# A change to a kernel

A Trainium2 kernel in raw Bass. Each change is traced through the code before it is run; then its result is given, and at the end why.

## The inputs

From the reference program:

~~~python
kernel_name = 'mk_recurrent_d2_jaxref_r8_4ec2f4'
~~~

The reference program's inputs, by name, type and shape:

~~~text
L0_attn_x: float32 [16, 512, 128]
L0_attn_w_att_val: float32 [16, 8, 8]
L0_attn_wv_w: float32 [128, 128]
L0_attn_wv_b: float32 [128]
L0_attn_out_w: float32 [128, 128]
L0_attn_out_b: float32 [128]
L0_ffn_W1: float32 [8, 128, 512]
L0_ffn_W2: float32 [8, 512, 128]
L0_ffn_Wg: float32 [128, 8]
L0_ffn_bg: float32 [8]
L1_attn_wq: float32 [128, 128]
L1_attn_wk: float32 [128, 128]
L1_attn_wv: float32 [128, 128]
L1_attn_wgq: float32 [128, 64]
L1_attn_wgk: float32 [128, 64]
L1_attn_wgv: float32 [128, 64]
L1_attn_r_out_w: float32 [64, 128]
L1_attn_gate_local_w: float32 [16, 8]
L1_attn_gate_remote_w: float32 [16, 8]
L1_attn_w_out: float32 [128, 128]
L1_ffn_wqkv: float32 [2, 128, 1536]
L1_ffn_q_scale: float32 [2, 64]
L1_ffn_k_scale: float32 [2, 64]
L1_ffn_wo: float32 [2, 512, 128]
L1_ffn_ln_g: float32 [2, 128]
L1_ffn_ln_b: float32 [2, 128]
L1_ffn_w1: float32 [2, 128, 682]
L1_ffn_b1: float32 [2, 682]
L1_ffn_w2: float32 [2, 341, 128]
L1_ffn_b2: float32 [2, 128]
~~~

## The kernel

This version passes the check below. Parts that the changes do not touch are left out, as marked.

~~~python
import collections
from contextlib import ExitStack
import numpy as np
import concourse.bass as bass
from concourse import mybir
ALU = mybir.AluOpType
ACT = mybir.ActivationFunctionType
AX = mybir.AxisListType
F32 = mybir.dt.float32
BF16 = mybir.dt.bfloat16
I32 = mybir.dt.int32
P = 128
B, T, E = 16, 512, 128
NT = T // P
# ... lines 15 to 22 left out
WIN = 32
LH, NL = 8, 64
POOL = T // NL
FH, FD, FW = 8, 64, 64
INNER = FH * FD
# ... lines 28 to 32 left out
SPLIT = 3
# ... lines 34 to 37 left out
WBLOCKS = T // WIN
# ... lines 39 to 45 left out
H_TIMES = ((0, 30), (122.1, 195.9))
FEED = ((0, 180), (0, 296))
F_AT = {"sync": FEED, "gpsimd": FEED, "tensor": FEED, "scalar": FEED, "vector": FEED}
B_AT = 5
LAYER = 89
LAYER_AT = 1
FEED_AT = ((67, 1), (5.8, 0.25))
UNIT = 4.4
FINISH = 11.2
QKV = 8
HEAD_SCALE = float(D0) ** -0.5
QK_SCALE = 8.0
def shape_constants():
# ... lines 59 to 79 left out
    head = np.arange(P) // D0
# ... lines 81 to 100 left out
class Banks:
# ... lines 102 to 115 left out
    def brought(self, product, engine):
        return self.outs[product][engine]
# ... lines 118 to 130 left out
def in_order(*plans):
    at = [(float(np.interp(slot, *times)), i, n, (product, engines, emptied))
# ... lines 133 to 136 left out
    while any(h is not None for h in heads):
        n = min((h, i) for i, h in enumerate(heads) if h is not None)[1]
        heads[n] = next(streams[n], None)
def mixer_kernel(nc, x_in, att_w, wv0T, wv0_b, wo0T, wo0_b, W12, Wg, bg, wq, wk, wv, wgq, wgk, wgv,
# ... lines 141 to 143 left out
    with ctx:
# ... lines 145 to 147 left out
        def sem(name):
            sems.append(ctx.enter_context(nc.semaphore(name)))
            return sems[-1]
# ... lines 151 to 172 left out
        kq_a = sb("kq_a", [P, 2, T])
# ... lines 174 to 180 left out
        parts_a = prob_a[:, 0:3, :].rearrange("p a t -> p (a t)").bitcast(BF16).rearrange("p (w c t) -> p w c t", w=2, t=T)
# ... lines 182 to 206 left out
        ss, rn = sb("ss", [P, 2, 2 * FH]), sb("rn", [P, 2, 2 * FH])
# ... lines 208 to 216 left out
        qk_raw, sq = (take_area(4 * INNER).rearrange("p (b a n) -> p b a n", b=2, a=2) for _ in range(2))
        turned = prob_f[:].rearrange("p r t -> p (r t)").rearrange("p (a c n) -> p a c n", a=2, c=2)
# ... lines 219 to 230 left out
        def transposes(dst, src, n=E, inc=None):
            for t in range(NT):
                last = nc.tensor.transpose(dst[0:n, t * P:(t + 1) * P], src[:, t, :], ident[:])
            last.then_inc(inc, 1)
        def chain(eng, s):
            count = [0]
            def link(ins):
                count[0] += 1
                ins.then_inc(s, 1)
                eng.wait_ge(s, count[0])
            return link
        s_weights, s_setup, s_zeroed = sem("weights"), sem("setup"), sem("zeroed")
        m_early, m_filled, m_x = sem("m_early"), sem("m_filled"), [sem(f"m_x{c}") for c in range(4)]
        m_var, m_rstd, m_xn, m_dve = sem("m_var"), sem("m_rstd"), sem("m_xn"), sem("m_dve")
        m_tposed, m_tout, m_logits = sem("m_tposed"), sem("m_tout"), sem("m_logits")
        m_hot, m_ranks, m_pos, m_sorted = sem("m_hot"), sem("m_ranks"), sem("m_pos"), sem("m_sorted")
        m_w, m_xs, m_ys = ([sem(f"{n}{i}") for i in range(k)] for n, k in (("m_w", 3), ("m_xs", 4), ("m_ys", 2)))
        m_slotT, m_slotT_out, m_hid, m_gelu, m_y, m_y_out = (
            sem(n) for n in ("m_slotT", "m_slotT_out", "m_hid", "m_gelu", "m_y", "m_y_out"))
# ... lines 250 to 283 left out
        with nc.Block() as block:
            @block.sync
            def _(sp):
                for dst, src in ((ident[:], consts["ident"]), (Wg_s[:], Wg), (bg_s[:], bg.partition_broadcast(P)),
                                 (tri[:], consts["tri"]), (block_at[:], consts["block_at"]), (part_off[:], consts["part_off"]),
                                 (ones_sq[:], consts["ones_bf"][0:1, 0:P].rearrange("o n -> (o n)").partition_broadcast(P))):
                    sp.dma_start(dst, src).then_inc(m_early, 16)
# ... lines 291 to 296 left out
                for at in fills:
                    n = min(PR_F * T, SLOTS * E // P - at)
                    sp.dma_start(rows[:, at:at + n], zeros[:, 0:n]).then_inc(m_filled, 16)
# ... lines 300 to 314 left out
                for l in range(DEPTH):
                    loads += [(dst[:, l:l + 1], src[l, :].rearrange("(d o) -> d o", o=1)) for dst, src in ((lng_s, ln_g), (lnb_s, ln_b))]
# ... lines 317 to 324 left out
                for dst, src in loads:
                    sp.dma_start(dst, src).then_inc(s_weights, 16)
                sp.wait_ge(m_logits, B)
                sp.dma_start(rotary, consts["rotary"].rearrange("p (a t d) -> p a t d", a=4, d=FD)).then_inc(s_weights, 16)
# ... lines 329 to 366 left out
            def _(pe):
                pe.wait_ge(m_early, 16 * 7)
                def row_logits(r):
                    pe.wait_ge(m_tout, r + 1)
                    for t in range(NT):
                        n = NT * r + t
                        last = nc.tensor.matmul(banks[2][:, n * NX:(n + 1) * NX], kq_a[:, r % 2, t * P:(t + 1) * P], Wg_s[:],
# ... lines 374 to 428 left out
            def _(act):
                for r in range(B):
# ... lines 431 to 433 left out
                    nc.scalar.activation(kq_a[:, r % 2, :], banks[r % 2][:], ACT.Copy).then_inc(m_tout, 1)
# ... lines 435 to 442 left out
            def _(dve):
# ... lines 444 to 469 left out
                def normalise(c):
                    dve.wait_ge(m_rstd, c + 1)
                    for i in range(16):
                        x = x_tile(16 * c + i)
                        last = nc.vector.tensor_scalar(x, x, m_mv[:, c % 2, i, 0:1], m_rs[:, c % 2, 1, i:i + 1],
                                                       ALU.subtract, ALU.mult)
# ... lines 476 to 484 left out
                link(nc.vector.tensor_tensor(logit, by_expert(banks[2][:]), bg_s[:].unsqueeze(1).to_broadcast([P, TILES, NX]), ALU.add))
                link(nc.vector.tensor_reduce(out=m_max, in_=logit, op=ALU.max, axis=AX.X))
                link(nc.vector.tensor_tensor(first_e, logit, m_max.unsqueeze(2).to_broadcast([P, TILES, NX]), ALU.is_equal))
# ... lines 488 to 490 left out
                link(nc.vector.tensor_scalar(before_e, before_e, -1.0, 1.0, ALU.mult, ALU.add))
                link(nc.vector.tensor_tensor(hot, before_e, first_e, ALU.mult))
# ... lines 493 to 495 left out
                step, now = 1, 0
                while step < TILES:
                    nc.vector.tensor_copy(scan[1 - now][:, 0:step], scan[now][:, 0:step])
                    link(nc.vector.tensor_tensor(scan[1 - now][:, step:], scan[now][:, step:], scan[now][:, 0:TILES - step], ALU.add))
                    step, now = 2 * step, 1 - now
# ... lines 501 to 511 left out
                link(nc.vector.tensor_tensor(scan[1 - now], by_expert(banks[4][:]), m_base[:].unsqueeze(1).to_broadcast([P, TILES, NX]),
                                             ALU.subtract))
                link(nc.vector.tensor_tensor(place, place, scan[1 - now], ALU.subtract))
                link(nc.vector.tensor_tensor(place, place, hot, ALU.mult))
                link(nc.vector.tensor_reduce(out=m_posf, in_=place, op=ALU.add, axis=AX.X))
                nc.vector.tensor_copy(pos[:], m_posf).then_inc(m_pos, 1)
                link(nc.vector.tensor_tensor(m_cmp, block_at[:].unsqueeze(2).to_broadcast([P, NBLK, NX]),
                                             m_base[:].unsqueeze(1).to_broadcast([P, NBLK, NX]), ALU.is_ge))
                link(nc.vector.tensor_reduce(out=m_blocks[:], in_=m_cmp, op=ALU.add, axis=AX.X))
                link(nc.vector.tensor_scalar(m_blocks[:], m_blocks[:], float(P), part_off[:, 0:1], ALU.mult, ALU.add))
# ... lines 522 to 533 left out
                def rotary_tables(l, a):
                    s = qks[:, l, a, :].unsqueeze(1)
                    nc.vector.tensor_tensor(rotf[:, l, 2 * a], rotary[:, 2 * a], s.to_broadcast([P, NT, FD]), ALU.mult)
                    for lo in (0, FD // 2):
                        hi = FD // 2 - lo
                        nc.vector.tensor_tensor(
                            rotf[:, l, 2 * a + 1, :, hi:hi + 32], rotary[:, 2 * a + 1, :, lo:lo + 32],
                            s[:, :, hi:hi + 32].to_broadcast([P, NT, 32]), ALU.mult)
                for j in range(NBLK + 2):
                    if j < NBLK:
                        slots_out(j)
                    if j == 8:
                        dve.wait_ge(s_setup, 1)
                        blk = blocks[:].unsqueeze(2).to_broadcast([P, H0, D0])
                        nc.vector.tensor_tensor(attW[:].rearrange("p (h e) -> p h e", e=D0), blk,
                                                att_c[:].unsqueeze(1).to_broadcast([P, H0, D0]), ALU.mult)
                        for g in range(2):
                            nc.vector.tensor_scalar(gateW[:, g, :], blocks[:], gcol[:, g:g + 1], None, ALU.mult)
                    if j in range(10, 10 + 2 * DEPTH):
                        rotary_tables((j - 10) // 2, j % 2)
                    if j >= 2:
                        outputs_out(j - 2)
                for V in (V_f, V_s):
                    nc.vector.memset(V[:, :, :, FD:FD + 1], 1.0)
        def engine_sems(p):
            return {e: sem(f"{p}_emptied_by_{e}") for e in ("act", "dve")}
        a_x_in, a_xn, a_split, a_spill = (sem(n) for n in ("a_x_in", "a_xn", "a_split", "a_spill"))
        a_stack = [sem(f"a_stack{g}") for g in range(G)]
        a_mparts, a_mrow = sem("a_mparts"), [sem(f"a_mrow{g}") for g in range(G)]
        a_av, a_og, a_tanh, a_x1 = (sem(n) for n in ("a_av", "a_og", "a_tanh", "a_x1"))
        a_pos, a_y = sem("a_pos"), sem("a_y")
        a_filled, a_emptied = sem("a_filled"), engine_sems("a")
        h_emptied, h_mparts = engine_sems("h"), sem("h_mparts")
        a_dve_step = sem("a_dve_step")
        b_xn, b_pool, b_turned, b_prob, b_av, b_out, b_gate, b_mix = (
            sem(n) for n in ("b_xn", "b_pool", "b_turned", "b_prob", "b_av", "b_out", "b_gate", "b_mix"))
        f_xn_kept, f_x_kept, f_s_kept = sem("f_xn_kept"), sem("f_x_kept"), sem("f_s_kept")
        b_emptied = engine_sems("b")
        f_filled, f_emptied, y_emptied = sem("f_filled"), engine_sems("f"), engine_sems("y")
        f_dve_step = sem("f_dve_step")
        f_var, f_rstd = ([sem(f"{n}{l}") for l in range(DEPTH)] for n in ("f_var", "f_rstd"))
        a_var, a_rstd, b_var, b_rstd = sem("a_var"), sem("a_rstd"), sem("b_var"), sem("b_rstd")
        f_sq, f_root, f_rot, f_mparts = (sem(n) for n in ("f_sq", "f_root", "f_rot", "f_mparts"))
        f_wo, f_mid = sem("f_wo"), sem("f_mid")
        f_x, f_w2, f_bias = ([sem(f"{n}{l}") for l in range(DEPTH)] for n in ("f_x", "f_w2", "f_bias"))
        f_tanh, f_out, f_stored = sem("f_tanh"), sem("f_out"), sem("f_stored")
        first = [[("first", g, j, t) for j in range(4) for t in range(NT)] for g in range(G)]
        second = [[("second", g, k, j) for k in range(NT) for j in range(4)] for g in range(G)]
        plan_head = [(4.5, "xnT", ["act"]), (6, "xw", ["act"]), (6, "v", ["dve"])]
        plan_head += [(16 + 0.7 * n, f, ["dve"]) for n, f in enumerate(first[0])] + [(29, ("mT", 0), ["act"])]
        plan_a = []
        for g in range(G):
            for n in range(16):
                if g + 1 < G:
                    plan_a.append((A_GROUP[g] + 1.2 * n, first[g + 1][n], ["dve"]))
# ... lines 589 to 600 left out
        for l in range(DEPTH):
            s0, half = LAYER_AT + LAYER * l, (plan_x, plan_y)[l]
            for t in range(NT + 2):
                if t >= 2:
                    plan_x += [(s0 + QKV * (t - 2) + 10 + 0.2 * a, ("qkT", l, t - 2, a), ["act"]) for a in range(2)]
                if t < NT:
                    at = s0 + (3 * t if t < 2 else QKV * (t - 2) + 10.5)
                    plan_x += [(at + 0.3 * n, (product, l, t), ["act"]) for n, product in enumerate(("fq", "fk", "fv"))]
                if t >= 2:
                    plan_x += [(s0 + QKV * (t - 2) + 12, ("ffirst", l, t - 2, a), ["dve"]) for a in range(2)]
            plan_x += [(s0 + 39, ("fmT", l), ["act"])]
            for n in range(PAIRS + 2):
                at = s0 + 41 + UNIT * n
                if n < PAIRS:
                    plan_x += [(at, ("fsecond", l, n, a), ["act"]) for a in range(2)]
                if n >= 2:
                    plan_x += [(at + 1.2, ("foT", l, n - 2), ["act"])]
                if 0 < n <= PAIRS:
                    plan_x += [(at + 2 + 0.3 * h, ("fav", l, n - 1, h), ["dve"]) for h in range(2)]
# ... lines 620 to 624 left out
        def layernorm(at, link, src, dst, stats, mv, rs, inc, var, rstd, count):
            for t in range(NT):
                last = nc.vector.bn_stats(stats[:, t, :], src[:, t, :])
            link(last)
            yield at
            for t in range(NT):
                last = nc.vector.bn_aggr(mv[:, t, :], stats[:, t, :])
            link(last)
            nc.vector.tensor_scalar(rs[:, 0, :], mv[:, :, 1], EPS, None, ALU.add).then_inc(var, 1)
            yield at + 0.3
            nc.vector.wait_ge(rstd, count)
            for t in range(NT):
                last = nc.vector.tensor_scalar(dst[:, t, :], src[:, t, :], mv[:, t, 0:1], rs[:, 1, t:t + 1],
                                               ALU.subtract, ALU.mult)
            last.then_inc(inc, 1)
        def split(at, link, src, res, parts, inc):
            link(nc.vector.tensor_copy(parts[0], src))
            yield at + 0.1
            link(nc.vector.tensor_tensor(res, src, parts[0], ALU.subtract))
            yield at + 0.2
            link(nc.vector.tensor_copy(parts[1], res))
            yield at + 0.3
            link(nc.vector.tensor_tensor(res, res, parts[1], ALU.subtract))
            yield at + 0.4
            nc.vector.tensor_copy(parts[2], res).then_inc(inc, 1)
        def split_max(link, nmax, mhi, parts, inc):
            link(nc.vector.tensor_copy(mhi, nmax))
            nc.vector.tensor_copy(parts[0], mhi)
            nc.vector.tensor_tensor(parts[1], nmax, mhi, ALU.subtract).then_inc(inc, 1)
        def spill(sp, parts_q, parts_k, dq, dk, s):
            for c in range(2 * SPLIT - 1):
                sp.dma_start(dq[:, c], parts_q[:, c % SPLIT, :]).then_inc(s, 16)
                if c < SPLIT:
                    sp.dma_start(dk[:, c], parts_k[:, c, :]).then_inc(s, 16)
        SPILLED, STACKED = (3 * SPLIT - 1) * 16, 2 * SPLIT * 16
        def load_stack(sp, dq, dk, h, n, Qst, Kst, s):
            rows = SPLIT * D0
            q_rows, k_rows = (d[h:h + n].rearrange("h c d t -> (c d) h t") for d in (dq, dk))
            for i in range(SPLIT):
# ... lines 664 to 669 left out
        def head_sync(sp, bk, b, after_body):
# ... lines 671 to 673 left out
            sp.dma_start(x_a[:], x_in[b, :, :].rearrange("o (n p) f -> p (o n) f", p=P)).then_inc(a_x_in, 16)
            yield 9.5
            sp.wait_ge(a_split, 1)
            spill(sp, parts_a[:, 1], parts_a[:, 0], dq_a, dk_a, a_spill)
            yield 12
            sp.wait_ge(a_spill, SPILLED)
# ... lines 680 to 686 left out
            sp.wait_ge(*bk.brought(("mT", 0), "act"))
# ... lines 688 to 690 left out
        def a_sync(sp, bk):
            for g in range(G):
                yield A_GROUP[g] - 1
                if g:
                    sp.wait_ge(*bk.brought(("mT", g), "act"))
# ... lines 696 to 700 left out
        def head_tensor(pe, bk):
            yield 4.5
            pe.wait_ge(a_xn, 1)
            transposes(bk.take(pe, "xnT"), xn_a, inc=a_filled)
            yield 6
            pe.wait_ge(*bk.brought("xnT", "act"))
            nc.tensor.matmul(bk.take(pe, "xw")[:], attW[:], kq_a[:, 0, :], start=True, stop=True).then_inc(a_filled, 1)
            ps = bk.take(pe, "v")
            for t in range(NT):
                last = nc.tensor.matmul(ps[:, t * E:(t + 1) * E], kq_a[:, 0, t * P:(t + 1) * P], wv0_s[:], start=True, stop=True)
# ... lines 711 to 721 left out
        def a_tensor(pe, bk):
# ... lines 723 to 731 left out
            def values(g, k):
                pe.wait_ge(*bk.brought(("second", g, k, 3), "act"))
# ... lines 734 to 740 left out
            for g in range(G):
# ... lines 742 to 761 left out
                transposes(bk.take(pe, ("oT", g)), og_a[:].rearrange("p (t q) -> p t q", q=P), inc=a_filled)
            yield A_PROJ
            pe.wait_ge(*bk.brought(("oT", G - 1), "dve"))
            transposes(bk.take(pe, "otokT"), otok_a, inc=a_filled)
            yield A_PROJ + 2
            pe.wait_ge(*bk.brought("otokT", "act"))
# ... lines 768 to 770 left out
            last.then_inc(a_filled, 1)
        def a_gpsimd(pool, row):
            yield 0
            nc.gpsimd.tensor_copy(pos_row[:], pos[:, row]).then_inc(a_pos, 1)
            pool.wait_ge(a_pos, 1)
            for t in range(NT):
                nc.gpsimd.indirect_dma_start(
                    out=y_a[:, t * E:(t + 1) * E], out_offset=None, in_=ys_d,
                    in_offset=bass.IndirectOffsetOnAxis(ap=pos_row[:, t:t + 1], axis=0)).then_inc(a_y, 16)
            yield A_END
            pool.wait_ge(a_y, 16 * NT)
            pool.dma_reset(range(a_y.num, a_y.num + 1))
        def head_gpsimd(pool):
            yield 1
            pool.wait_ge(a_var, 1)
            nc.gpsimd.tensor_tensor(rs_a[:, 1, :], rs_a[:, 0, :], minus_half[:, 0:NT], ALU.pow).then_inc(a_rstd, 1)
        def head_scalar(act, bk, after_body):
            yield 4.6
            for n, product in enumerate(("xnT", "xw")):
                nc.scalar.activation(kq_a[:, n, :], bk.full(act, product)[:], ACT.Copy).then_inc(h_emptied["act"], 1)
                if n == 0:
                    yield 6.1
            yield 29.05
            if after_body:
                act.wait_ge(a_mrow[2], 16)
            nc.scalar.activation(mT_a[:, 0, :], bk.full(act, ("mT", 0))[0:8, :], ACT.Copy).then_inc(h_emptied["act"], 1)
        def a_scalar(act, bk):
            def bring(product, dst, func=ACT.Copy, rows=P, **kw):
# ... lines 799 to 819 left out
            act.wait_ge(a_y, 16 * NT)
            nc.scalar.activation(th_a[:], y_a[:], ACT.Tanh, scale=0.5).then_inc(a_tanh, 1)
        def head_vector(dve, bk, link, after_body):
            emptied = h_emptied["dve"]
            yield 1
            dve.wait_ge(a_x_in, 16)
            yield from layernorm(1.2, link, x_a, xn_a, stats_a, mv_a, rs_a, a_xn, a_var, a_rstd, 1)
            yield 6.2
            ps = bk.full(dve, "v")
            nc.vector.tensor_tensor(V_a[:, :, :, 0:D0], ps[:].rearrange("p (t h d) -> p t h d", t=NT, d=D0),
                                    bv0[:].rearrange("p (h d) -> p h d", d=D0).unsqueeze(1)
                                    .to_broadcast([P, NT, H0, D0]), ALU.add).then_inc(emptied, 1)
            yield 6.5
            dve.wait_ge(*bk.brought("xw", "act"))
            yield from split(6.5, link, kq_a[:], kq_a[:], [parts_a[:, :, c, :] for c in range(SPLIT)], a_split)
            for n, f in enumerate(first[0]):
                _, _, j, t = f
                yield 16 + 0.7 * n
                nc.vector.tensor_reduce(out=nmax_a[:, 0, t, j:j + 1], in_=bk.full(dve, f)[:], op=ALU.max, axis=AX.X,
                                        negate=True).then_inc(emptied, 1)
            yield 28
            dve.wait_ge(*bk.brought(first[0][-1], "dve"))
            split_max(link, nmax_a[:, 0], mhi_a[:, 0], [mparts_a[:, 0, :, p, :] for p in range(2)], h_mparts)
        def a_vector(dve, bk, link, beside_f):
            emptied = a_emptied["dve"]
            def first_pass(g, n):
                _, _, j, t = f = first[g][n]
                nc.vector.tensor_reduce(out=nmax_a[:, g, t, j:j + 1], in_=bk.full(dve, f)[:], op=ALU.max, axis=AX.X,
                                        negate=True).then_inc(emptied, 1)
            def max_parts(g):
                dve.wait_ge(*bk.brought(first[g][-1], "dve"))
                split_max(link, nmax_a[:, g], mhi_a[:, g], [mparts_a[:, g, :, p, :] for p in range(2)], a_mparts)
            for g in range(G):
# ... lines 853 to 862 left out
                nc.vector.tensor_tensor(otok_a[:, :, 32 * g:32 * g + 32].rearrange("p t (j d) -> p t j d", d=D0),
                                        ps[:, :, :, 0:D0], rden_a[:].unsqueeze(3).to_broadcast([P, NT, 4, D0]),
                                        ALU.mult).then_inc(emptied, 1)
# ... lines 866 to 868 left out
            nc.vector.tensor_tensor(s_a[:].rearrange(tiles, e=E), ps[:].rearrange(tiles, e=E),
                                    bo0[:].unsqueeze(1).to_broadcast([P, NT, E]), ALU.add).then_inc(emptied, 1)
            yield A_END + 1
            dve.wait_ge(a_tanh, 1)
            link(nc.vector.scalar_tensor_tensor(out=th_a[:], in0=th_a[:], scalar=1.0, in1=y_a[:], op0=ALU.add, op1=ALU.mult))
            yield A_END + 1.2
            link(nc.vector.tensor_tensor(th_a[:], th_a[:], s_a[:], ALU.mult))
# ... lines 876 to 878 left out
            nc.vector.scalar_tensor_tensor(out=x1_a[:].rearrange("p t e -> p (t e)"), in0=th_a[:], scalar=0.5,
                                           in1=x_a[:].rearrange("p t e -> p (t e)"), op0=ALU.mult, op1=ALU.add).then_inc(a_x1, 1)
        def b_sync(sp, bk, beside_f, fk):
            yield 1.3
            sp.wait_ge(*bk.brought("bxnT", "act"))
# ... lines 884 to 899 left out
        def b_tensor(pe, bk):
            yield 1
            pe.wait_ge(b_xn, 1)
            transposes(bk.take(pe, "bxnT"), xn_n, inc=a_filled)
            yield 2
            pe.wait_ge(*bk.brought("bxnT", "act"))
# ... lines 906 to 917 left out
            for i in range(2):
                yield 3 + 0.2 * i
                ps = bk.take(pe, ("bv", i))
                for n in range(WBLOCKS // 2):
                    at = WIN * (WBLOCKS // 2 * i + n)
                    for a in range(2):
                        last = nc.tensor.matmul(ps[64 * a:64 * a + 64, n * 64:(n + 1) * 64], xnT_b[:, at:at + KEYS],
# ... lines 925 to 927 left out
            pe.wait_ge(*bk.brought("q", "act"))
# ... lines 929 to 934 left out
            def latent_scores(t):
                if t == 0:
                    pe.wait_ge(*bk.brought("gkv", "dve"))
                ps = bk.take(pe, ("bscores", t))
                nc.tensor.matmul(ps[:], ident_bf[:], lat_q[:, t, :].unsqueeze(1).to_broadcast([P, LH, NL]), start=True, stop=False,
# ... lines 940 to 942 left out
            def window_scores(u):
                if u == LH // 2:
                    pe.wait_ge(*bk.brought("k", "act"))
                i, tp = divmod((u - LH // 2) // 2, 2)
                pair = [bk.take(pe, ("bscores", u + m)) for m in range(2)]
                for ps in pair:
                    for tt in range(2):
                        nc.tensor.matmul(ps[:, tt * 4 * KEYS:(tt + 1) * 4 * KEYS], ident_bf[:],
                                         win[:, min(2 * tp + tt, 1)].unsqueeze(1).to_broadcast([P, 4, KEYS]),
                                         start=(tt == 0), stop=False, skip_group_check=True)
                for tt in range(2):
                    for j in range(4):
                        for w in range(P // WIN):
                            for m, ps in enumerate(pair):
                                rows, at = slice(64 * i + 32 * m, 64 * i + 32 * m + 32), (2 * tp + tt) * P + WIN * w
                                last = nc.tensor.matmul(ps[WIN * w:WIN * w + WIN, (4 * tt + j) * KEYS:(4 * tt + j + 1) * KEYS],
                                                        qT_b[rows, j % 2, at:at + WIN], kT_b[rows, j // 2, at:at + KEYS],
# ... lines 960 to 968 left out
            def values(u):
                pe.wait_ge(*bk.brought(("bprobT", u), "act"))
                if u == 0:
                    pe.wait_ge(*bk.brought(("bv", 1), "act"))
                    pe.wait_ge(*bk.brought(("bv", 1), "dve"))
                if u >= 2 and u % 2 == 0:
                    pe.wait_ge(b_out, u // 2)
                probT, at = probT_b[u % 2], 72 * (u % 2)
                for n in range(4):
                    for w in range(P // WIN):
# ... lines 979 to 983 left out
                        last = nc.tensor.matmul(acc_a[WIN * w:WIN * w + WIN, at + 18 * n:at + 18 * n + 18],
# ... lines 985 to 987 left out
            def remote(n):
# ... lines 989 to 991 left out
                else:
                    pe.wait_ge(*bk.brought("remT", "act"))
# ... lines 994 to 1017 left out
            transposes(bk.take(pe, "mixT"), mix_b[:].rearrange("p (t e) -> p t e", e=E), inc=a_filled)
            yield B_AT + UNITS + 7
            pe.wait_ge(*bk.brought("mixT", "act"))
# ... lines 1021 to 1024 left out
        def b_scalar(act, bk, beside_f):
# ... lines 1026 to 1046 left out
            for n in range(UNITS + 3):
                if 1 <= n <= UNITS:
                    yield B_AT + n
                    act.wait_ge(*bk.brought(("bscores", n - 1), "dve"))
# ... lines 1051 to 1070 left out
        def b_vector(dve, bk, link, beside_f):
# ... lines 1072 to 1076 left out
            yield from layernorm(0.2, link, x1_a, xn_n, stats_b, mv_b, rs_b, b_xn, b_var, b_rstd, 1)
            yield 1.5
            dve.wait_ge(*bk.brought("bxnT", "act"))
            link(nc.vector.tensor_reduce(out=pool_b[:], in_=xnT_b[:, WIN:WIN + T].rearrange("p (l t) -> p l t", t=POOL),
                                         op=ALU.add, axis=AX.X))
            nc.vector.tensor_scalar(pool_b[:], pool_b[:], 1.0 / POOL, None, ALU.mult).then_inc(b_pool, 1)
            yield 2.6
            ps = bk.full(dve, "gkv")
            nc.vector.tensor_tensor(gk_b, ps[0:NL, 0:NL].unsqueeze(1).to_broadcast([NL, LH, NL]),
                                    blocks[0:NL, 0:LH].unsqueeze(2).to_broadcast([NL, LH, NL]), ALU.mult)
# ... lines 1087 to 1095 left out
            dve.wait_ge(*bk.brought("gates", "act"))
            g2 = gate_b[:].rearrange("p t g h -> p (t g h)")
            nc.vector.tensor_scalar(g2, g2, 0.5, 0.5, ALU.mult, ALU.add).then_inc(b_gate, 1)
            def out_pair(p):
# ... lines 1100 to 1103 left out
                if p < 2:
                    last = nc.vector.tensor_tensor(
                        rem_b[:, 2 * p:2 * p + 2, :].rearrange("p t (h d) -> p (t h) d", d=D0), av[:, :, 0:D0],
                        rden.unsqueeze(2).to_broadcast([P, 16, D0]), ALU.mult)
                else:
                    i, tp = divmod(p - 2, 2)
                    for m in range(2):
                        at, n = 32 * (2 * i + m), slice(8 * m, 8 * m + 8)
                        last = nc.vector.tensor_tensor(
                            loc_b[:, 2 * tp:2 * tp + 2, at:at + 32].rearrange("p t (j d) -> p t j d", d=D0),
                            av[:, n, 0:D0].rearrange("p (t j) d -> p t j d", j=4),
                            rden[:, n].rearrange("p (t j) -> p t j", j=4).unsqueeze(3).to_broadcast([P, 2, 4, D0]), ALU.mult)
                last.then_inc(b_out, 1)
            heads = "p t (h d) -> p t h d"
            def gate(g):
                return gate_b[:, :, g, :].unsqueeze(3).to_broadcast([P, NT, H0, D0])
            for n in range(UNITS + 5):
                if n < UNITS:
# ... lines 1122 to 1127 left out
                    nc.vector.tensor_tensor(prob_b[n % 3].rearrange("p (n k) -> p n k", k=KEYS), ps,
                                            max_b[:, n % 2].unsqueeze(2).to_broadcast([P, 8, KEYS]), ALU.subtract).then_inc(emptied, 1)
# ... lines 1130 to 1132 left out
                if n == 9:
                    yield B_AT + 9.7
                    dve.wait_ge(b_gate, 1)
                    nc.vector.tensor_tensor(mix_b[:].rearrange("p (t h d) -> p t h d", t=NT, d=D0),
                                            bk.full(dve, "rproj")[:].rearrange("p (t h d) -> p t h d", t=NT, d=D0),
                                            gate(1), ALU.mult).then_inc(emptied, 1)
# ... lines 1139 to 1141 left out
            link(nc.vector.tensor_tensor(loc, loc, gate(0), ALU.mult))
            yield B_AT + UNITS + 5.5
            dve.wait_ge(*bk.brought("rproj", "dve"))
            nc.vector.tensor_tensor(mix_b[:], mix_b[:], loc_b.rearrange("p t e -> p (t e)"), ALU.add).then_inc(b_mix, 1)
        def finish_sync(sp, row):
# ... lines 1147 to 1149 left out
            yield LAYER_AT + DEPTH * LAYER
            sp.wait_ge(f_stored, 16)
        def b_gpsimd(pool):
            yield 0.5
            pool.wait_ge(b_var, 1)
            nc.gpsimd.tensor_tensor(rs_b[:, 1, :], rs_b[:, 0, :], minus_half[:, 0:NT], ALU.pow).then_inc(b_rstd, 1)
        def f_gpsimd(pool):
            for l in range(DEPTH):
                for t in range(NT):
                    yield LAYER_AT + LAYER * l + QKV * t + 4
                    pool.wait_ge(f_sq, NT * l + t + 1)
                    nc.gpsimd.tensor_tensor(rn[:, t % 2], ss[:, t % 2], minus_half[:], ALU.pow).then_inc(f_root, 1)
                if l == 0:
                    yield from feed_gpsimd(pool, 0)
        def feed_gpsimd(pool, l):
            yield feed_slot(l, 4)
            pool.wait_ge(f_var[l], 1)
            nc.gpsimd.tensor_tensor(rs_f[:, 1, :], rs_f[:, 0, :], minus_half[:, 0:NT], ALU.pow).then_inc(f_rstd[l], 1)
            nc.gpsimd.tensor_tensor(x_f[:], x_f[:], b2_s[:, l, :].unsqueeze(1).to_broadcast([P, NT, E]), ALU.add)\
                .then_inc(f_bias[l], 1)
        def f_tensor(pe, fk, after_finish):
            for l in range(DEPTH):
                s0 = LAYER_AT + LAYER * l
                def queries_keys_T(t):
                    pe.wait_ge(f_rot, NT * l + t + 1)
                    for a in range(2):
                        if a:
                            yield s0 + QKV * t + 10.2
                        ps = fk.take(pe, ("qkT", l, t, a))
                        for c in range(FH // 2):
                            last = nc.tensor.transpose(ps[:, c * P:(c + 1) * P], qk_raw[:, t % 2, a, c * P:(c + 1) * P], ident[:])
                        last.then_inc(f_filled, 1)
                def queries_first(t):
                    pe.wait_ge(*fk.brought(("qkT", l, t, 1), "act"))
                    heads = [fk.take(pe, ("ffirst", l, t, a)) for a in range(2)]
                    for ps in heads:
                        nc.tensor.matmul(ps[:], ident_bf[:], band_q[:, min(t, 1)].unsqueeze(1).to_broadcast([P, PAIRS, P]),
                                         start=True, stop=False, skip_group_check=True)
                    for c in range(PAIRS):
                        for w in range(2):
                            for a, ps in enumerate(heads):
                                d, out_q = slice(FD * a, FD * a + FD), slice(FW * w, FW * w + FW)
# ... lines 1192 to 1196 left out
                for t in range(NT + 2):
                    if t >= 2:
                        yield s0 + QKV * (t - 2) + 10
                        yield from queries_keys_T(t - 2)
                    if t < NT:
                        at = s0 + (3 * t if t < 2 else QKV * (t - 2) + 10.5)
                        yield at
                        if l and t == 0:
                            pe.wait_ge(*fk.brought(("fnext", l - 1), "act"))
                        for n, product in enumerate(("fq", "fk", "fv")):
                            if n:
                                yield at + 0.3 * n
                            nc.tensor.matmul(fk.take(pe, (product, l, t))[:], (hT if l == 0 else hT_f)[:, t * P:(t + 1) * P],
                                             wqkv_s[:, l, n * INNER:(n + 1) * INNER], start=True, stop=True).then_inc(f_filled, 1)
                    if t >= 2:
                        yield s0 + QKV * (t - 2) + 12
                        queries_first(t - 2)
                yield s0 + 39
                pe.wait_ge(f_mparts, l + 1)
                transposes(fk.take(pe, ("fmT", l)), mparts_f[:].rearrange("p t a h -> p t (a h)"), 2 * FH, f_filled)
                def keys_first(c):
                    if c == 0:
                        pe.wait_ge(*fk.brought(("fmT", l), "act"))
# ... lines 1220 to 1223 left out
                    for w in range(NW):
                        for a, ps in enumerate(heads):
                            d, q = slice(FD * a, FD * a + FD), slice(FW * w, min(FW * w + 2 * FW, T))
# ... lines 1227 to 1231 left out
                def values_f(c):
                    pe.wait_ge(*fk.brought(("fsecond", l, c, 1), "act"))
                    for half in range(2):
                        if half:
                            yield s0 + 41 + UNIT * (c + 1) + 2.3
                        ps = fk.take(pe, ("fav", l, c, half))
                        for tt in range(2):
                            for a in range(2):
                                n, t = 2 * tt + a, 2 * half + tt
                                for w, V in enumerate((V_s, V_f)):
                                    q0 = t * P + FW * w
                                    last = nc.tensor.matmul(ps[FW * w:FW * w + FW, n * (FD + 1):(n + 1) * (FD + 1)],
# ... lines 1244 to 1246 left out
                def projected(c):
                    pe.wait_ge(*fk.brought(("foT", l, c), "act"))
# ... lines 1249 to 1254 left out
                for n in range(PAIRS + 2):
                    yield s0 + 41 + UNIT * n
                    if n < PAIRS:
                        keys_first(n)
                    if n >= 2:
                        yield s0 + 41 + UNIT * n + 1.2
                        pe.wait_ge(*fk.brought(("fav", l, n - 2, 1), "dve"))
                        transposes(fk.take(pe, ("foT", l, n - 2)), otok_f[:, n % 2], inc=f_filled)
                    yield s0 + 41 + UNIT * n + 2
                    if 0 < n <= PAIRS:
                        yield from values_f(n - 1)
                    if n >= 2:
                        yield s0 + 41 + UNIT * n + 2.6
                        projected(n - 2)
                if l + 1 < DEPTH:
                    yield feed_slot(l, 1)
                    pe.wait_ge(f_mid, l + 1)
                    yield from feed_tensor(pe, fk, l)
                    yield feed_slot(l, 21)
                    pe.wait_ge(f_x[l], 1)
                    transposes(fk.take(pe, ("fnext", l)), x_f, inc=f_filled)
        def feed_tensor(pe, fk, l):
            yield feed_slot(l, 1)
            transposes(fk.take(pe, ("fx", l)), x_f, inc=f_filled)
            yield feed_slot(l, 2.5)
            pe.wait_ge(*fk.brought(("fx", l), "act"))
            transposes(fk.take(pe, ("fback", l)), hT_f[:].rearrange("p (t q) -> p t q", q=P), inc=f_filled)
            yield feed_slot(l, 9)
            pe.wait_ge(*fk.brought(("fback", l), "dve"))
            transposes(fk.take(pe, ("fnT", l)), xn_b, inc=f_filled)
            for c, (c0, n) in enumerate(HC):
                yield feed_slot(l, 11 + 2 * c)
                if c == 0:
                    pe.wait_ge(*fk.brought(("fnT", l), "act"))
# ... lines 1289 to 1293 left out
            for c, (c0, n) in enumerate(HC):
                yield feed_slot(l, 15.6 + 2 * c)
                pe.wait_ge(*fk.brought(("fa", l, c), "dve"))
# ... lines 1297 to 1313 left out
        def f_scalar(act, fk):
            bring, shifted = f_bring(act, fk, f_emptied)
            for l in range(DEPTH):
                s0 = LAYER_AT + LAYER * l
                def queries_keys_T(t):
# ... lines 1319 to 1321 left out
                    yield s0 + QKV * t + 10.2
# ... lines 1323 to 1325 left out
                for t in range(NT + 2):
                    if t >= 2:
                        yield s0 + QKV * (t - 2) + 10
                        yield from queries_keys_T(t - 2)
                    if t < NT:
                        at = s0 + (3 * t if t < 2 else QKV * (t - 2) + 10.5)
                        yield at
                        n = NT * l + t
                        if n >= 2:
                            act.wait_ge(f_sq, n - 1)
                            act.wait_ge(*fk.made(("qkT", (n - 2) // NT, (n - 2) % NT, 1)))
                        for a, product in enumerate(("fq", "fk")):
                            if a:
                                yield at + 0.4
                            bring((product, l, t), sq[:, t % 2, a, :], ACT.Square, last=False)
                            yield at + 0.2 + 0.4 * a
                            bring((product, l, t), qk_raw[:, t % 2, a, :])
                        yield at + 0.8
                        ps = fk.full(act, ("fv", l, t))
                        v = ps[:].rearrange("p (h d) -> p h d", d=FD)
                        nc.scalar.activation(V_s[0:FW, t, :, 0:FD], v[0:FW], ACT.Copy)
                        yield at + 0.9
                        if t + 1 < NT:
                            nc.scalar.activation(V_s[FW:P, t + 1, :, 0:FD], v[FW:P], ACT.Copy)
                            yield at + 1
                        nc.scalar.activation(V_f[:, t, :, 0:FD], v, ACT.Copy).then_inc(f_emptied["act"], 1)
                yield s0 + 39
                bring(("fmT", l), mT_f[0:2 * FH, :], rows=slice(0, 2 * FH))
                for n in range(PAIRS + 2):
                    yield s0 + 41 + UNIT * n
                    if n < PAIRS:
                        if n >= 2:
                            act.wait_ge(*fk.made(("fav", l, n - 2, 1)))
                        for a in range(2):
                            if a:
                                yield s0 + 41 + UNIT * n + 0.6
                            bring(("fsecond", l, n, a), prob_f[:, 2 * (n % 2) + a, :], ACT.Exp, scale=QK_SCALE)
                    if n >= 2:
                        yield s0 + 41 + UNIT * n + 1.2
                        bring(("foT", l, n - 2), oT_f[:, n - 2, :])
                if l + 1 < DEPTH:
                    yield from feed_scalar(act, fk, l)
                    yield feed_slot(l, 21.5)
                    shifted(("fnext", l))
        def feed_scalar(act, fk, l):
# ... lines 1371 to 1376 left out
            for c, (c0, n) in enumerate(HC):
                yield feed_slot(l, 11 + 2 * c)
                if c:
                    act.wait_ge(*fk.brought(("fa", l, c - 1), "dve"))
                nc.scalar.activation(gelu_l[l][0:n, :], fk.full(act, ("fg", l, c))[0:n, :], ACT.Gelu,
                                     bias=b1_s[0:n, l, 1, c:c + 1]).then_inc(emptied["act"], 1)
        def finish_vector(dve, link):
# ... lines 1384 to 1386 left out
            link(nc.vector.scalar_tensor_tensor(out=mix_f[:], in0=mix_f[:], scalar=1.0, in1=x_f[:].rearrange(flat),
                                                op0=ALU.add, op1=ALU.mult))
            yield FINISH + 2.2
            link(nc.vector.tensor_tensor(mix_f[:], mix_f[:], s_b[:], ALU.mult))
            yield FINISH + 2.4
            nc.vector.scalar_tensor_tensor(out=x_f[:].rearrange(flat), in0=mix_f[:], scalar=0.5, in1=x_b[:].rearrange(flat),
                                           op0=ALU.mult, op1=ALU.add).then_inc(f_out, 1)
        def f_vector(dve, fk, link, after_finish):
            emptied = f_emptied["dve"]
            flat = "p t e -> p (t e)"
            for l in range(DEPTH):
                s0 = LAYER_AT + LAYER * l
                def highest(t, at):
                    for a in range(2):
                        yield at + 0.2 * a
                        nc.vector.tensor_reduce(out=nmax_f[:, t].rearrange("p (c a) -> p c a", a=2)[:, :, a],
                                                in_=fk.full(dve, ("ffirst", l, t, a))[:].rearrange("p (c k) -> p c k", k=P),
                                                op=ALU.max, axis=AX.X, negate=True).then_inc(emptied, 1)
                for t in range(NT):
                    yield s0 + QKV * t + 3
                    n = NT * l + t
                    raw = qk_raw[:, t % 2]
                    dve.wait_ge(*fk.brought(("fk", l, t), "act"))
                    link(nc.vector.tensor_reduce(out=ss[:, t % 2], in_=sq[:, t % 2].rearrange("p a (h d) -> p (a h) d", d=FD),
                                                 op=ALU.add, axis=AX.X))
                    nc.vector.tensor_scalar(ss[:, t % 2], ss[:, t % 2], 1e-24, None, ALU.max).then_inc(f_sq, 1)
                    for a in range(2):
                        yield s0 + QKV * t + 3.5 + 0.5 * a
                        last = nc.vector.tensor_tensor(
                            turned[:, a].rearrange("p c (h d) -> p c h d", d=FD),
                            raw[:, a].rearrange("p (h d) -> p h d", d=FD).unsqueeze(1).to_broadcast([P, 2, FH, FD]),
                            rotf[:, l, 2 * a:2 * a + 2, t, :].unsqueeze(2).to_broadcast([P, 2, FH, FD]), ALU.mult)
                    link(last)
                    cos, sin = (turned[:, :, c].rearrange("p a (h d) -> p a h d", d=FD) for c in range(2))
                    for lo in (0, FD // 2):
                        yield s0 + QKV * t + 4.5 + lo / FD
                        hi = FD // 2 - lo
                        last = nc.vector.tensor_tensor(cos[:, :, :, lo:lo + 32], cos[:, :, :, lo:lo + 32], sin[:, :, :, hi:hi + 32], ALU.add)
                    link(last)
                    if t:
                        yield from highest(t - 1, s0 + QKV * t + 8)
                    yield s0 + QKV * t + 9
                    dve.wait_ge(f_root, n + 1)
                    nc.vector.tensor_tensor(raw.rearrange("p a (h d) -> p a h d", d=FD), cos,
                                            rn[:, t % 2].rearrange("p (a h) -> p a h", a=2).unsqueeze(3)
                                            .to_broadcast([P, 2, FH, FD]), ALU.mult).then_inc(f_rot, 1)
                yield from highest(NT - 1, s0 + QKV * NT + 5)
                yield s0 + 38
                dve.wait_ge(*fk.brought(("ffirst", l, NT - 1, 1), "dve"))
                split_max(link, nmax_f[:], mhi_f[:], [mparts_f[:, :, p, :] for p in range(2)], f_mparts)
                for c in range(PAIRS):
                    yield s0 + 41 + UNIT * (c + 1) + 2
                    if c >= 2:
                        dve.wait_ge(*fk.made(("foT", l, c - 2)))
                    for half in range(2):
                        if half:
                            yield s0 + 41 + UNIT * (c + 1) + 2.3
                        heads = "p (t a d) -> p t a d"
                        ps = fk.full(dve, ("fav", l, c, half))[:, 0:4 * (FD + 1)].rearrange(heads, t=2, a=2)
                        link(nc.vector.reciprocal(rden_f[:, half], ps[:, :, :, FD]))
                        nc.vector.tensor_tensor(otok_f[:, c % 2, 2 * half:2 * half + 2, :].rearrange("p t (a d) -> p t a d", a=2),
                                                ps[:, :, :, 0:FD], rden_f[:, half].unsqueeze(3).to_broadcast([P, 2, 2, FD]),
                                                ALU.mult).then_inc(emptied, 1)
                    dve.wait_ge(*fk.brought(("fav", l, c, 1), "dve"))
                yield s0 + 66
# ... lines 1452 to 1458 left out
                if l + 1 < DEPTH:
                    yield from feed_vector(dve, fk, link, l)
        def feed_vector(dve, fk, link, l):
# ... lines 1462 to 1465 left out
            yield from layernorm(feed_slot(l, 4), link, ps[:].rearrange("p (t e) -> p t e", e=E), xn_b, stats_f, mv_f, rs_f, emptied,
                                 f_var[l], f_rstd[l], 1)
            for c, (c0, n) in enumerate(HC):
                yield feed_slot(l, 12 + 2 * c)
                dve.wait_ge(*fk.brought(("fg", l, c), "act"))
                nc.vector.scalar_tensor_tensor(out=u_l[l][c][0:n, :], in0=fk.full(dve, ("fa", l, c))[0:n, :],
                                               scalar=b1_s[0:n, l, 0, c:c + 1], in1=gelu_l[l][0:n, :],
                                               op0=ALU.add, op1=ALU.mult).then_inc(emptied, 1)
# ... lines 1474 to 1480 left out
        def iteration(row_a, row_next, row_f, row_done):
            body, head, ffn, finish = (row is not None for row in (row_a, row_next, row_f, row_done))
            plans = ((body, A_TIMES, plan_a, a_emptied), (body, B_TIMES, plan_b, b_emptied), (head, H_TIMES, plan_head, h_emptied))
            bk = Banks(banks[0:3], a_filled, in_order(*(plan for given, *plan in plans if given)))
            fk = Banks(banks[4:7], f_filled, in_order(*((F_AT["tensor"], plan, emptied) for given, plan, emptied in
                                                         ((ffn, plan_x, f_emptied), (finish, plan_y, y_emptied)) if given)))
            def streams(*sets):
                merge(*(timed(times, stream) for given, times, stream in sets if given))
            with nc.Block() as block:
                @block.sync
                def _(sp):
                    streams((body, A_TIMES, a_sync(sp, bk)), (body, B_TIMES, b_sync(sp, bk, ffn, fk)),
                            (head, H_TIMES, head_sync(sp, bk, row_next, body)),
                            (ffn, F_AT["sync"], f_sync(sp, fk, finish)), (finish, F_AT["sync"], finish_sync(sp, row_done)))
                @block.gpsimd
                def _(pool):
                    streams((body, A_TIMES, a_gpsimd(pool, row_a)), (body, B_TIMES, b_gpsimd(pool)),
                            (head, H_TIMES, head_gpsimd(pool)), (ffn, F_AT["gpsimd"], f_gpsimd(pool)), (finish, F_AT["gpsimd"], feed_gpsimd(pool, 1)))
                @block.tensor
                def _(pe):
                    streams((body, A_TIMES, a_tensor(pe, bk)), (body, B_TIMES, b_tensor(pe, bk)),
                            (head, H_TIMES, head_tensor(pe, bk)), (ffn, F_AT["tensor"], f_tensor(pe, fk, finish)), (finish, F_AT["tensor"], feed_tensor(pe, fk, 1)))
                @block.scalar
                def _(act):
                    streams((body, A_TIMES, a_scalar(act, bk)), (body, B_TIMES, b_scalar(act, bk, ffn)),
                            (head, H_TIMES, head_scalar(act, bk, body)), (ffn, F_AT["scalar"], f_scalar(act, fk)),
                            (finish, F_AT["scalar"], feed_scalar(act, fk, 1)), (finish, F_AT["scalar"], finish_scalar(act)))
                @block.vector
                def _(dve):
                    link_a, link_f = chain(dve, a_dve_step), chain(dve, f_dve_step)
                    streams((body, A_TIMES, a_vector(dve, bk, link_a, ffn)), (body, B_TIMES, b_vector(dve, bk, link_a, ffn)),
                            (head, H_TIMES, head_vector(dve, bk, link_a, body)), (ffn, F_AT["vector"], f_vector(dve, fk, link_f, finish)),
                            (finish, F_AT["vector"], feed_vector(dve, fk, link_f, 1)), (finish, F_AT["vector"], finish_vector(dve, link_f)))
# ... lines 1514 to 1530 left out
def kernel(**inputs):
    import concourse.bacc as bacc
    from concourse.bass_utils import run_bass_kernel_spmd
# ... lines 1534 to 1553 left out
~~~

## The check

Each version is built for the chip and then run in the instruction-level simulator with its race detector on. The run must end, and the outputs must be finite and agree with the reference within bounds. A version can fail by a data race, a semaphore race, a deadlock, NaN or inf, wrong values, a read of memory that it has not written, or a refusal by the build. The simulator fills memory that was never written with NaN and refuses most reads of bytes that still belong to an earlier tile. The race detector takes semaphore waits and drains, with what follows from them, as order. Queue order serves between TensorE's matmuls and transposes, except in the row-tile case below; on another engine it does not order a compute instruction's write after an earlier compute instruction's read, whatever the distance. It also counts as data races, when nothing orders them, two engines on one PSUM bank and 32-partition quadrant, reads included; two matmuls from different row tiles of one tiling mode into one bank and quadrant; and two Pool instructions in which different Q7 cores both read or both write the same 16 partitions, the cores being counted from each operand's start partition. A wait on an engine's compute instruction covers its earlier compute instructions. Most reads of SBUF or PSUM bytes last written under another tensor's name are refused, padding included.

## Change 1, to the kernel above

~~~diff
--- before.py
+++ after.py
@@ -557,7 +557,7 @@
                     nc.vector.memset(V[:, :, :, FD:FD + 1], 1.0)
         def engine_sems(p):
             return {e: sem(f"{p}_emptied_by_{e}") for e in ("act", "dve")}
-        a_x_in, a_xn, a_split, a_spill = (sem(n) for n in ("a_x_in", "a_xn", "a_split", "a_spill"))
+        a_x_in, a_xn, a_split_step, a_split, a_spill = (sem(n) for n in ("a_x_in", "a_xn", "a_split_step", "a_split", "a_spill"))
         a_stack = [sem(f"a_stack{g}") for g in range(G)]
         a_mparts, a_mrow = sem("a_mparts"), [sem(f"a_mrow{g}") for g in range(G)]
         a_av, a_og, a_tanh, a_x1 = (sem(n) for n in ("a_av", "a_og", "a_tanh", "a_x1"))
@@ -637,16 +637,16 @@
                 last = nc.vector.tensor_scalar(dst[:, t, :], src[:, t, :], mv[:, t, 0:1], rs[:, 1, t:t + 1],
                                                ALU.subtract, ALU.mult)
             last.then_inc(inc, 1)
-        def split(at, link, src, res, parts, inc):
-            link(nc.vector.tensor_copy(parts[0], src))
-            yield at + 0.1
-            link(nc.vector.tensor_tensor(res, src, parts[0], ALU.subtract))
-            yield at + 0.2
-            link(nc.vector.tensor_copy(parts[1], res))
-            yield at + 0.3
-            link(nc.vector.tensor_tensor(res, res, parts[1], ALU.subtract))
-            yield at + 0.4
-            nc.vector.tensor_copy(parts[2], res).then_inc(inc, 1)
+        def split(pool, src, res, parts, step, inc):
+            nc.gpsimd.tensor_copy(parts[0], src).then_inc(step, 1)
+            pool.wait_ge(step, 1)
+            nc.gpsimd.tensor_tensor(res, src, parts[0], ALU.subtract).then_inc(step, 1)
+            pool.wait_ge(step, 2)
+            nc.gpsimd.tensor_copy(parts[1], res).then_inc(step, 1)
+            pool.wait_ge(step, 3)
+            nc.gpsimd.tensor_tensor(res, res, parts[1], ALU.subtract).then_inc(step, 1)
+            pool.wait_ge(step, 4)
+            nc.gpsimd.tensor_copy(parts[2], res).then_inc(inc, 1)
         def split_max(link, nmax, mhi, parts, inc):
             link(nc.vector.tensor_copy(mhi, nmax))
             nc.vector.tensor_copy(parts[0], mhi)
@@ -780,10 +780,13 @@
             yield A_END
             pool.wait_ge(a_y, 16 * NT)
             pool.dma_reset(range(a_y.num, a_y.num + 1))
-        def head_gpsimd(pool):
+        def head_gpsimd(pool, bk):
             yield 1
             pool.wait_ge(a_var, 1)
             nc.gpsimd.tensor_tensor(rs_a[:, 1, :], rs_a[:, 0, :], minus_half[:, 0:NT], ALU.pow).then_inc(a_rstd, 1)
+            yield 6.5
+            pool.wait_ge(*bk.brought("xw", "act"))
+            split(pool, kq_a[:], kq_a[:], [parts_a[:, :, c, :] for c in range(SPLIT)], a_split_step, a_split)
         def head_scalar(act, bk, after_body):
             yield 4.6
             for n, product in enumerate(("xnT", "xw")):
@@ -829,9 +832,6 @@
             nc.vector.tensor_tensor(V_a[:, :, :, 0:D0], ps[:].rearrange("p (t h d) -> p t h d", t=NT, d=D0),
                                     bv0[:].rearrange("p (h d) -> p h d", d=D0).unsqueeze(1)
                                     .to_broadcast([P, NT, H0, D0]), ALU.add).then_inc(emptied, 1)
-            yield 6.5
-            dve.wait_ge(*bk.brought("xw", "act"))
-            yield from split(6.5, link, kq_a[:], kq_a[:], [parts_a[:, :, c, :] for c in range(SPLIT)], a_split)
             for n, f in enumerate(first[0]):
                 _, _, j, t = f
                 yield 16 + 0.7 * n
@@ -1495,7 +1495,7 @@
                 @block.gpsimd
                 def _(pool):
                     streams((body, A_TIMES, a_gpsimd(pool, row_a)), (body, B_TIMES, b_gpsimd(pool)),
-                            (head, H_TIMES, head_gpsimd(pool)), (ffn, F_AT["gpsimd"], f_gpsimd(pool)), (finish, F_AT["gpsimd"], feed_gpsimd(pool, 1)))
+                            (head, H_TIMES, head_gpsimd(pool, bk)), (ffn, F_AT["gpsimd"], f_gpsimd(pool)), (finish, F_AT["gpsimd"], feed_gpsimd(pool, 1)))
                 @block.tensor
                 def _(pe):
                     streams((body, A_TIMES, a_tensor(pe, bk)), (body, B_TIMES, b_tensor(pe, bk)),
~~~

### Trace

1. The diff, hunk by hunk.
   - Hunk 1 adds a semaphore `a_split_step` between `a_xn` and `a_split`.
   - Hunk 2 rewrites `split`. It was a DVE generator using `link`. It is now a plain function issuing five `nc.gpsimd` instructions with increments of `step` and waits for 1, 2, 3, 4, and a last increment of `inc`.
   - Hunk 3 gives `head_gpsimd` the argument `bk`, a yield at 6.5, a wait on `bk.brought("xw", "act")`, and the `split` call over `kq_a` and `parts_a`.
   - Hunk 4 removes the same wait and call from `head_vector`.
   - Hunk 5 passes `bk` in the gpsimd stream.

2. Hunk 1, the semaphore. It is made through `sem(name)`, which appends to `sems`, as its neighbours are. Values per iteration: +1 from each of four Pool instructions, ending at 4, with waits at 1, 2, 3, 4 on the same queue. Only Pool increments it, one instruction at a time, so no other increment can meet a wait. The clearing code between iterations is among left-out lines; the neighbours `a_xn` and `a_split` need clearing too, since they are awaited at 1 in each iteration. Nothing separates the new name from them.

3. Hunk 2, operands. `kq_a[:]` is [128, 2, 512] in SBUF. `parts_a` comes from `prob_a[:, 0:3, :]` bitcast to BF16: 3 × 512 fp32 words give 3072 bf16 values, viewed as w=2, c=3, t=512. Each `parts_a[:, :, c, :]` is [128, 2, 512]. Shapes agree. No operand is in PSUM, which the Trainium skill's GPSIMD page forbids for this engine; copy and two-input arithmetic are ordinary Pool work. Every operand starts at partition 0, so core k serves partitions 16k to 16k+15 in all five.

4. Hunk 2, the chain inside Pool. Copy 1 writes parts 0, wait 1. Subtract 2 reads parts 0 and rewrites `kq_a`, wait 2. Copy 3 writes parts 1, wait 3. Subtract 4 rewrites `kq_a`, wait 4. Copy 5 writes parts 2 and increments `a_split`. Each read follows a wait on its producer. Copy 5's completion covers the earlier ones, so `sp.wait_ge(a_split, 1)` before `spill` orders all three parts. The internal chain closes.

5. Hunk 4, the `link` counter. `chain` counts at build time, and the increments and waits of `a_dve_step` both go down by the same four. The counts of the remaining links stay consistent with their own increments. The loop over `first[0]` still waits in `bk.full(dve, f)`. No printed wait uses a fixed value of `a_dve_step`.

6. Can the new Pool wait close a cycle? Slot 6.5 under `H_TIMES` is 122.1 + 6.5 × 2.46 = 138.1. The xw evacuation on ACT follows the yield at 6.1, or 137.1, and the xw matmul is at 6, or 136.9. The pow at slot 1, which `a_rstd` needs, is at 124.6 and comes before on Pool. The waiter on `a_split` is at 9.5, or 145.5. All these edges point forward in the merged order, so no circular wait appears.

7. Who else touches `parts_a`'s bytes, which are `prob_a`'s? The wait on xw by ACT covers ACT's earlier instructions, and ACT had awaited PE's xw matmul, which stands behind PE's earlier reads in its queue. That carries over unchanged from DVE to Pool. The exact body reads of `prob_a` are partly left out, but the wait itself is the same one.

8. Who else touches `kq_a`? Readers and writers in the head:
   - ACT writes `kq_a[:, 0, :]` for xnT, then `kq_a[:, 1, :]` for xw, each followed by `h_emptied["act"]` +1.
   - PE's xw matmul reads `kq_a[:, 0, :]` and increments `a_filled`.
   - PE's v matmuls read `kq_a[:, 0, t * P:(t + 1) * P]` for t = 0..3, as stationary operand: columns 0:128, a middle trip 256:384, last 384:512.
   - Pool's subtract 2 writes all of `kq_a[:]`, plane 0 included.

   The question is whether the four v matmuls are finished reading before subtract 2 writes.

9. Order before the change. `head_vector` ran `ps = bk.full(dve, "v")` at 6.2, and `full` waits until PE has filled v, which means all four v matmuls are complete. Only then came the split on the same DVE queue. That wait, standing earlier in the DVE stream, ordered the in-place write after the PE reads.

10. Order after the change. Pool's waits in `head_gpsimd` are `a_var` ≥ 1, then `bk.brought("xw", "act")`, then its own `step`. `brought` returns `self.outs[product][engine]`, a semaphore and value for ACT's evacuation: `h_emptied["act"]` at 2, as xnT and xw are ACT's first two in the head plan. ACT reaches it after `bk.full(act, "xw")`, which waits for PE's xw fill. In the PE stream xw is issued first, with its own `.then_inc(a_filled, 1)`, and the v matmuls come after it. So ACT's value 2 proves xnT and xw done and says nothing of v. A completion covers earlier PE instructions, never later ones.

11. Could another path supply it? The `step` semaphore is raised by Pool alone. DVE does await v, yet Pool awaits nothing that DVE raises after that: `a_var` is raised before v. `h_emptied["dve"]` is not awaited by Pool here. Copy 1 takes time on the chip, but elapsed time is no ordering to the race detector. Lines 711 to 721 belong to PE and cannot add a Pool wait inside the fully printed `head_gpsimd`. In the first, head-only iteration no body stream adds waits to Pool either.

12. Follow the failure. PE reads plane 0 of `kq_a` for v at t = 0..3; Pool rewrites the same bytes with nothing between. This is a write after read across two engines, unordered on every schedule. If Pool ever won, v would be built from x minus its bf16 part, a wrong value, but the detector reports the pair first.

13. Remaining places. DVE's v evacuation writes `V_a` and does not touch `kq_a`. The spill reads only the parts. Hunk 5 passes the `bk` defined in the same `iteration`, so the name resolves.

14. Weighing. Semaphore counts, operand rules and stream order hold. The lost order is the one that the `full(dve, "v")` wait gave to the in-place write of `kq_a[:, 0, :]`. It is missing in every iteration with a head, including the first. The forecast is a data race between PE's v matmuls and Pool's first subtraction.

Verdict before the run: it fails with a data race (chance of passing: 5 in 100).

### Result

The version failed with a data race.

~~~text
RaceCondition: Single-core race (core 0)
WRITE(kq_a) without proper synchronization with prior op READ(kq_a) which is PE instruction #682, but this WRITE is only synchronized with PE instructions through #681.
Prior Instruction I-2508 :  PE Matmult out=[dt.float32@bank2_set:[[512, 128], [1, 128]]] in=[dt.float32@wv0_s_set:[[128, 128], [1, 128]], dt.float32@kq_a_set:[[1024, 128], [1, 128]]] start_tensor_calc=True stop_tensor_calc=True tile_size=(128, 128) tile_position=(0, 0) 
Current Instruction I-2492 :  PL TensorTensor wait:S[a_split_step]>=1 out=[dt.float32@kq_a_set:[[1024, 128], [1, 1024]]] in=[dt.float32@kq_a_set:[[1024, 128], [1, 1024]], dt.bfloat16@prob_a_set:[[8192, 128], [1536, 2], [1, 512]]] op=AluOpType.subtract  update:S[a_split_step]++1
~~~

## Trying a fix

Step 10 found it. I-2508, PE #682, is a v matmul reading `kq_a` into bank2; I-2492 is Pool's first subtract, synchronized only through #681, the xw matmul. Pool must wait for v's evacuation by DVE, the order that the move off DVE lost.

~~~diff
--- before.py
+++ after.py
@@ -787,4 +787,5 @@
             yield 6.5
             pool.wait_ge(*bk.brought("xw", "act"))
+            pool.wait_ge(*bk.brought("v", "dve"))
             split(pool, kq_a[:], kq_a[:], [parts_a[:, :, c, :] for c in range(SPLIT)], a_split_step, a_split)
         def head_scalar(act, bk, after_body):
~~~

DVE evacuates v only after all four v matmuls have finished, so its increment orders both in-place Pool subtracts behind those reads. DVE's v slot is 6.2 and Pool's split slot is 6.5, and DVE needs only the earlier pow from Pool, so no cycle is expected. Later DVE increments follow the counted one. What remains is a second hazard on `kq_a` or `prob_a` in left-out lines that the first race hid. Chance of passing: 89 in 100.

The patched version passed the check.

The pass confirms that the v order was missing and that Pool's wait closes no cycle. The patched version was not run on a chip. It cures the fault and keeps the split on Pool, which now starts only after DVE's v evacuation. "Pool must wait for v's evacuation" is too strong: v's filled count would do. "DVE needs only the earlier pow" fits the head; merged DVE streams also await `f_root` and `b_rstd`. The feared second hazard did not appear.

## Why change 1 failed

The deciding rule comes from the message: a write must be synchronized with the prior read. The Trainium skill's overview agrees: engines run independently, and unsynchronised access to the same memory is a hazard. Before the change, `ps = bk.full(dve, "v")`, earlier in the same DVE stream, protected the in-place write. A chip has no order here either. If PE lagged, v would use residuals instead of the normalised input. Whether Pool's first copy usually hides this was not run.

The trace in hindsight. The forecast of the change was right. Step 10 decided it: ACT's value "says nothing of v", with step 9 naming the lost `bk.full(dve, "v")`.

Steps 9 and 10 rested on the left-out body of `Banks` and on the left-out increment after the v matmuls; the pass with one wait for v's evacuation agrees with them. Step 11's "Pool awaits nothing that DVE raises after that" holds for the printed head stream. In iterations with a body or a feed-forward part the merged Pool streams also wait on counts such as `b_var` and `f_sq`, and their placement rests partly on left-out lines.

Step 7's view of `prob_a` rested on left-out accesses. The failing message did not settle it, but the patched version passed with Pool still writing the parts there, and no second fault showed.

To carry over. When an in-place write moves to another engine, list every wait that stood earlier in the old engine's stream, not only the one next to the moved code, and check each reader and each other writer of the overwritten bytes against the new engine's waits. A wait that proves one matmul finished does not cover matmuls issued after it.
